# A change to a kernel

A Trainium2 kernel in raw Bass. Each change is traced through the code before it is run; then its result is given, and at the end why.

## The inputs

The reference program's inputs, by name, type and shape:

~~~text
x: float32 [32, 112, 256]
ctx_1024: float32 [32, 375, 256]
g_xattn: float32 [1]
g_ffn: float32 [1]
L0_xattn_Wq: float32 [64, 256]
L0_xattn_bq: float32 [64]
L0_xattn_Wk: float32 [64, 256]
L0_xattn_bk: float32 [64]
L0_xattn_Wv: float32 [256, 256]
L0_xattn_bv: float32 [256]
L0_ffn_Wr: float32 [256, 8]
L0_ffn_norm_w: float32 [8, 256]
L0_ffn_Wg: float32 [8, 256, 512]
L0_ffn_Wu: float32 [8, 256, 512]
L0_ffn_Wd: float32 [8, 512, 256]
L0_ffn_f_norm: float32 [256]
L0_ffn_fWg: float32 [256, 128]
L0_ffn_fWu: float32 [256, 128]
L0_ffn_fWd: float32 [128, 256]
~~~

## The kernel

This version passes the check below. Parts that the changes do not touch are left out, as marked.

~~~python
import numpy as np
import concourse.bass as bass
from concourse import mybir
from contextlib import ExitStack
F32 = mybir.dt.float32
F32R = mybir.dt.float32r
I32 = mybir.dt.int32
U32 = mybir.dt.uint32
ALU = mybir.AluOpType
ACT = mybir.ActivationFunctionType
AX = mybir.AxisListType
B, S, H, C = 32, 112, 256, 375
KC = C // 3
QK = 64
E, F, FB = 8, 512, 128
E2 = E + 2
CAP = 1024
N = B * S
G = 4
UNIT = 256
COLS = E * CAP // 128
FCOLS = 32
TABLE = COLS + FCOLS
UNITS = 40
PAY = 272
W_FB, W_INV, W_NONE = H + E, H + E + 1, H + E + 2
DUMMY = UNIT
LN_EPS, RMS_EPS = 1e-5, 1e-6
class Chain:
    def __init__(self, engine, sem):
        self.engine, self.sem, self.n = engine, sem, 0
    def put(self, ins):
        ins.then_inc(self.sem, 1)
        self.n += 1
    def link(self, ins):
        self.put(ins)
        self.engine.wait_ge(self.sem, self.n)
    def wait(self):
        self.engine.wait_ge(self.sem, self.n)
    def restart(self):
        if self.n:
            self.engine.wait_ge(self.sem, self.n)
            self.engine.sem_clear(self.sem)
            self.n = 0
def settle(engine, sem):
    engine.sem_inc(sem, 1)
class Counts:
    def __init__(self, engine, j):
        self.engine, self.j, self.kept = engine, j, {}
    def __call__(self, a, c):
        if isinstance(self.j, int):
            return a * self.j + c
        if (a, c) not in self.kept:
            self.kept[a, c] = self.engine.snap(self.j * a + c)
        return self.kept[a, c]
    def wait(self, sem, a, c):
        v = self(a, c)
        if not isinstance(v, int) or v > 0:
            self.engine.wait_ge(sem, v)
def build(nc, x, ctx_rows, g2, wqT, bq, wkT, bk, wvT, bv, wr, norms, wg, wu, wd, fwg, fwu, fwd, out):
    stack = ExitStack()
    with stack:
        def sb(name, shape, dt=F32):
            return stack.enter_context(nc.sbuf_tensor(name, shape, dt))
        def sem(name):
            return stack.enter_context(nc.semaphore(name))
        payload = nc.dram_tensor("payload", [N, PAY], F32).ap()
        ident = sb("ident", [128, 128])
        before = sb("before", [S, S])
# ... lines 70 to 79 left out
        zeros = sb("zeros", [128, 2 * H])
        exph = sb("exph", [S, 1])
        gate_copy = sb("gate_copy", [128, 2])
        gates = sb("gates", [128, 2])
# ... lines 84 to 90 left out
        bv_sb = sb("bv_sb", [KC, H])
        x_sb = sb("x_sb", [S, 4, H])
        ctx_sb = sb("ctx_sb", [KC, 4, 3, H])
        stat1 = sb("stat1", [S, 2, 6])
        mv1 = sb("mv1", [S, 2, 2])
        arg1 = sb("arg1", [S, 2, 1])
        rs1 = sb("rs1", [S, 2, 1])
        y_sb = sb("y_sb", [S, 2, H])
        yT = sb("yT", [128, 2, S])
        ctxT = sb("ctxT", [128, 2, C])
# ... lines 101 to 142 left out
        lc = sb("lc", [S, 2, G * 3])
        off = sb("off", [S, G * 3, 128])
        hot_lo = sb("hot_lo", [S, G * 3, 128], F32R)
        hot_col = sb("hot_col", [S, G * 3, TABLE], F32R)
# ... lines 147 to 183 left out
        bank = [stack.enter_context(nc.psum_tensor(f"bank{i}", [128, 512], F32)) for i in range(8)]
# ... lines 185 to 191 left out
        names = ("const_in wts_in w_aff c_gp c_dve c_tanh dve_own act_own pool_own "
                 "st1 rs1_ok y_ok yT_ps c0_ps c1_ps yT_ok c0_ok c1_ok kp_ps qp_ps kp_ok qp_ok s_ps z_ok "
                 "av_ps av_ok o_ps x1_ok st2 rs3_ok h_ok base_ok zs_ok inv_ok inv_rd hT_ps hT_ok lg_ps lg_ok "
                 "top_ok ex_ok pos_ps pos_rd cnt2_ok pos2_ps pos2_rd wd_ok lc_ok hlo_ok hot_ok carried tab_ps tab_ok ext_out "
                 "tot_ps plan_ok rows_ok fill_out raw_gu raw_dn gu_hi gu_split wd_hi wd_split gT_ps gT_hi gT_ok wi_ok hw_ok yo_ok yo_free "
                 "dn_ps settled").split()
# ... lines 198 to 209 left out
        LAST = B // G - 1
        N_CONST = 8
        def groups(engine, body, between=None, before_tail=None, first=0, loop=(2, 7), last=LAST + 3):
            for j in range(first, loop[0]):
                body(j)
            if between:
                between()
            with engine.Fori(loop[0], loop[1]) as j:
                body(j)
            if before_tail:
                before_tail()
            for j in range(loop[1], last):
                body(j)
        def there(j, k, off):
            return not isinstance(j, int) or 0 <= G * j + k + off < B
        def group_there(j, off):
            return not isinstance(j, int) or 0 <= j + off <= LAST
        block = stack.enter_context(nc.Block())
        @block.sync
        def _(sp):
# ... lines 230 to 234 left out
            sp.dma_start(wv_sb[:], wvT.rearrange("(k p) d -> p k d", p=128)).then_inc(s["const_in"], 16)
            def load_x(row, slot):
                sp.dma_start(x_sb[:, slot, :], x[bass.ds(row, S), :]).then_inc(x_in[slot], 16)
            def load_ctx(ctx_row, slot):
                sp.dma_start(ctx_sb[0:S, slot],
                             ctx_rows[bass.ds(ctx_row, 3 * S), :].rearrange("(p c) d -> p c d", c=3)).then_inc(ctx_in[slot], 16)
                sp.dma_start(ctx_sb[S:KC, slot],
                             ctx_rows[bass.ds(ctx_row + 3 * S, C - 3 * S), :].rearrange("(p c) d -> p c d", c=3)).then_inc(ctx_in[slot], 16)
            load_x(0, 0)
            load_ctx(0, 0)
# ... lines 245 to 253 left out
            def load_gate_up(src_g, src_u, src_n, width):
                sp.dma_start(raw_g[:, :, 0:width], src_g).then_inc(s["raw_gu"], 16)
                sp.dma_start(raw_u[:, :, 0:width], src_u).then_inc(s["raw_gu"], 16)
                with nc.allow_non_contiguous_dma(reason="8 B of a norm's weights per row"):
                    sp.dma_start(raw_n[:], src_n).then_inc(s["raw_gu"], 16)
            def expert_gate_up(e):
                load_gate_up(wg[bass.ds(e, 1)].rearrange("o (k p) f -> p (o k) f", p=128),
                             wu[bass.ds(e, 1)].rearrange("o (k p) f -> p (o k) f", p=128),
                             norms[:, bass.ds(e, 1), :].rearrange("p o k -> p (o k)"), F)
            def expert_down(e):
                sp.dma_start(raw_d[:], wd[bass.ds(e, 1)].rearrange("o (k p) d -> p (o k) d", p=128)).then_inc(s["raw_dn"], 16)
            def steps(j):
                n = Counts(sp, j)
                for k in range(4):
                    if there(j, k, 3):
                        n.wait(s["av_ps"], 4, k)
                        load_ctx(G * C * j + (k + 3) * C, (k + 3) % 4)
                        n.wait(s["x1_ok"], 4, k)
                        load_x(G * S * j + (k + 3) * S, (k + 3) % 4)
                    if there(j, k, -1):
                        row = G * S * j + (k - 1) * S
                        p = (k - 1) % 2
                        n.wait(s["h_ok"], 4, k)
                        sp.dma_start(payload[bass.ds(row, S), 0:H], h_sb[:, p, :]).then_inc(h_out[p], 16)
                        n.wait(s["base_ok"], 4, k)
                        sp.dma_start(out[bass.ds(row, S), :], base[:, p, :]).then_inc(base_out[p], 16)
                    if k == 0 and group_there(j, -2):
                        n.wait(s["wd_ok"], 1, -1)
                        with nc.allow_non_contiguous_dma(reason="64 B of weights per token"):
                            sp.dma_start(payload[bass.ds(G * S * (j - 2), G * S), H:PAY].rearrange("(g p) c -> p g c", g=G),
                                         extra[:]).then_inc(s["ext_out"], 16)
            def weights(e):
                if not isinstance(e, int) or e > 0:
                    sp.wait_ge(s["gu_split"], e)
                expert_gate_up(e)
                if not isinstance(e, int) or e > 0:
                    sp.wait_ge(s["wd_split"], e)
                expert_down(e)
# ... lines 292 to 298 left out
            sp.wait_ge(s["wd_split"], E)
            sp.dma_start(raw_d[:, 0, :], fwd).then_inc(s["raw_dn"], 16)
            for p in range(2):
                sp.wait_ge(base_out[p], 16 * B // 2)
        @block.gpsimd
        def _(pool):
            own = Chain(pool, s["pool_own"])
            gp = nc.gpsimd
            own.put(gp.memset(ones[:], 1.0))
            own.put(gp.iota(iota_i[:], [[1, 128]], 0, 0))
            own.put(gp.iota(ids_i[:], [[S, G]], 1 - G * S, 1))
            own.put(gp.iota(dummy_i[:], [[128, 2]], N + 1, 1))
            own.put(gp.memset(exph[:], -0.5))
            own.put(gp.memset(mi3[:], 0.0))
            own.put(gp.memset(extra[:], 0.0))
            own.put(gp.memset(table[:], 0.0))
            own.put(gp.memset(cnt2[:].bitcast(F32), 0.0))
            own.put(gp.memset(carry[:].bitcast(F32), 0.0))
            own.put(gp.memset(carry2[:].bitcast(F32), 0.0))
            own.link(gp.memset(zeros[:], 0.0))
            own.put(gp.affine_select(out=ident[:], in_=ones[:], compare_op=ALU.is_equal, fill=0.0, base=0,
                                     pattern=[[-1, 128]], channel_multiplier=1))
            own.link(gp.affine_select(out=before[:], in_=ones[0:S, 0:S], compare_op=ALU.is_gt, fill=0.0, base=0,
                                      pattern=[[1, S]], channel_multiplier=-1))
            pool.sem_inc(s["c_gp"], 1)
            pool.sem_inc(s["yo_free"], 1)
            pool.sem_inc(s["dn_ps"], 1)
            pool.wait_ge(s["c_tanh"], 3)
            def steps(j):
                n = Counts(pool, j)
                for k in range(4):
                    if there(j, k, 2):
                        p = k % 2
                        n.wait(s["st1"], 4, k + 3)
                        settle(pool, s["settled"])
                        own.link(gp.tensor_scalar(arg1[:, p, :], mv1[:, p, 1:2], 1.0, LN_EPS, ALU.mult, ALU.add))
                        gp.tensor_tensor(rs1[:, p, :], arg1[:, p, :], exph[:], ALU.pow).then_inc(s["rs1_ok"], 1)
                    if there(j, k, 0):
                        n.wait(s["z_ok"], 4, k + 1)
                        n.wait(s["o_ps"], 4, k)
                        own.link(gp.tensor_tensor(zs[:], z_sb[:, k % 2, 0, :], z_sb[:, k % 2, 1, :], ALU.add))
                        gp.tensor_tensor(zs[:], zs[:], z_sb[:, k % 2, 2, :], ALU.add).then_inc(s["zs_ok"], 1)
                    if there(j, k, -1):
                        p = (k - 1) % 2
                        n.wait(s["st2"], 4, k)
                        settle(pool, s["settled"])
                        own.link(gp.tensor_scalar(arg3[:, p, 0:1], mv2[:, p, 1:2], 1.0 + RMS_EPS, RMS_EPS * LN_EPS, ALU.mult, ALU.add))
                        gp.tensor_tensor(rs3[:, p, 0:1], arg3[:, p, 0:1], exph[:], ALU.pow).then_inc(s["rs3_ok"], 1)
                        own.link(gp.tensor_scalar(arg3[:, p, 1:2], mv2[:, p, 1:2], 1.0, LN_EPS, ALU.mult, ALU.add))
                        own.link(gp.tensor_tensor(rs3[:, p, 1:2], arg3[:, p, 1:2], exph[:], ALU.pow))
                        n.wait(s["rs3_ok"], 4, k)
                        own.put(gp.tensor_tensor(rs3[:, p, 2:3], arg3[:, p, 0:1], rs3[:, p, 0:1], ALU.mult))
                        own.put(gp.tensor_tensor(ab[:, p, 2:3], mv2[:, p, 0:1], rs3[:, p, 1:2], ALU.mult))
                        own.link(gp.tensor_scalar(ab[:, p, 0:1], rs3[:, p, 1:2], tg[0:S, 1:2], 1.0, ALU.mult, ALU.add))
                        own.link(gp.tensor_scalar(ab[:, p, 1:2], ab[:, p, 2:3], tg[0:S, 1:2], -1.0, ALU.mult, ALU.mult))
                        n.wait(s["inv_rd"], 4, k - 2)
                        gp.tensor_tensor(inv_t[:, p, :], rs3[:, p, 1:2], rs3[:, p, 2:3], ALU.mult).then_inc(s["inv_ok"], 1)
                        n.wait(base_out[p], 32, 16 * ((k - 1) // 2))
                        settle(pool, s["settled"])
                        gp.tensor_scalar(base[:, p, :], x1[:, p, :], ab[:, p, 0:1], ab[:, p, 1:2], ALU.mult, ALU.add).then_inc(s["base_ok"], 1)
                own.restart()
            for t in range(2):
                pool.wait_ge(s["st1"], t + 1)
                own.link(gp.tensor_scalar(arg1[:, t, :], mv1[:, t, 1:2], 1.0, LN_EPS, ALU.mult, ALU.add))
                gp.tensor_tensor(rs1[:, t, :], arg1[:, t, :], exph[:], ALU.pow).then_inc(s["rs1_ok"], 1)
            own.restart()
            groups(pool, steps)
            pool.wait_ge(s["plan_ok"], 1)
            pool.wait_ge(s["ext_out"], 16 * (B // G))
            pool.wait_ge(s["fill_out"], 16)
            for p in range(2):
                pool.wait_ge(h_out[p], 16 * B // 2)
                pool.wait_ge(base_out[p], 16 * B // 2)
            pool.wait_ge(s["rows_ok"], 1)
            def gather(u, col):
                own.link(gp.tensor_copy(gidx_now[:], gidx[:, bass.ds(col, 2)]))
                for i in range(2):
                    gp.indirect_dma_start(out=hg[:, i, :], out_offset=None, in_=payload,
                                          in_offset=bass.IndirectOffsetOnAxis(ap=gidx_now[:, i:i + 1], axis=0)).then_inc(hg_in[i], 16)
                own.put(gp.tensor_copy(sidx_u[:, bass.ds(u, 1), :].rearrange("p o c -> p (o c)"), sidx[:, bass.ds(col, 2)]))
            def ahead(u, parity):
                col = pool.value_load(ucol[0:1, bass.ds(u + 1, 1)], min_val=0, max_val=TABLE - 2)
                pool.wait_ge(s["wi_ok"], pool.snap(u + 1))
                settle(pool, s["settled"])
                gp.tensor_tensor(hw[:, bass.ds(parity * 2, 2), :], hg[:, :, 0:H], wi_next[:].unsqueeze(2).to_broadcast([128, 2, H]),
                                 ALU.mult).then_inc(s["hw_ok"], 1)
                pool.wait_ge(s["hw_ok"], pool.snap(u + 1))
                pool.wait_ge(s["gT_ps"], pool.snap(u + 1))
                gather(u + 1, col)
            def scatter(u):
                pool.wait_ge(s["yo_ok"], pool.snap(u + 2))
                own.link(gp.tensor_copy(sidx_now[:], sidx_u[:, bass.ds(u, 1), :].rearrange("p o c -> p (o c)")))
                for i in range(2):
                    gp.indirect_dma_start(out=out, out_offset=bass.IndirectOffsetOnAxis(ap=sidx_now[:, i:i + 1], axis=0),
                                          in_=yo[:, i, :], in_offset=None, compute_op=ALU.add).then_inc(added[i], 16)
# ... lines 394 to 413 left out
        def _(act_e):
# ... lines 415 to 419 left out
            sc.activation(bv_sb[:], bv_sb[:], ACT.Copy, scale=tg[0:KC, 0:1]).then_inc(s["c_tanh"], 1)
            def head(n, k, off):
                c = k + off + 1
                n.wait(s["c0_ps"], 4, c)
                sc.activation(ctxT[:, 0, :], ps_c0[:, 0:C], ACT.Copy).then_inc(s["c0_ok"], 1)
                n.wait(s["c1_ps"], 4, c)
                sc.activation(ctxT[:, 1, :], ps_c1[:, 0:C], ACT.Copy).then_inc(s["c1_ok"], 1)
                n.wait(s["yT_ps"], 4, c)
                sc.activation(yT[:], ps_q[:, 0:2 * S].rearrange("p (k q) -> p k q", k=2), ACT.Copy).then_inc(s["yT_ok"], 1)
            def proj(n, k, off):
                c = k + off + 1
                n.wait(s["kp_ps"], 4, c)
                sc.activation(kpT[:], ps_k[0:QK, 0:C], ACT.Identity, bias=bk_sb[:]).then_inc(s["kp_ok"], 1)
                n.wait(s["qp_ps"], 4, c)
                sc.activation(qpT[:], ps_q[0:QK, 2 * S:3 * S], ACT.Identity, bias=bq_sb[:]).then_inc(s["qp_ok"], 1)
            def hot_rows(n, part):
                size = 3
                n.wait(s["lc_ok"], 1, -1)
                n.wait(s["tab_ps"], 1, -2)
                for i in range(part * size, (part + 1) * size):
                    last = sc.activation(off[:, i, :], iota_f[0:S, :], ACT.Abs, scale=-1.0, bias=lc[:, 0, i:i + 1])
                last.then_inc(s["act_own"], 1)
                n.wait(s["act_own"], 4, part - 7)
                sc.activation(hot_lo[:, part * size:(part + 1) * size, :], off[:, part * size:(part + 1) * size, :],
                              ACT.Relu, scale=-1.0, bias=ones[0:S, 0:1]).then_inc(s["hlo_ok"], 1)
            def steps(j):
                n = Counts(act_e, j)
                for k in range(4):
                    if there(j, k, 0):
                        n.wait(s["s_ps"], 4, k + 1)
                        n.wait(s["zs_ok"], 4, k - 1)
                        sc.activation(z_sb[:, k % 2], ps_s[0:KC, 0:3 * S].rearrange("p (c q) -> p c q", c=3),
                                      ACT.Sigmoid, scale=1.0 / float(np.sqrt(QK))).then_inc(s["z_ok"], 1)
                    if there(j, k, -2):
                        n.wait(s["hT_ps"], 4, k - 1)
                        sc.activation(hT[:], ps_v[:, 2 * S:4 * S].rearrange("p (k q) -> p k q", k=2), ACT.Copy).then_inc(s["hT_ok"], 1)
                    if k == 2 and group_there(j, -1):
                        n.wait(s["top_ok"], 1, 0)
                        sc.activation(sg[:, 0, :], expo[:], ACT.Sigmoid)
                        sc.activation(sg[:, 1, :], expo[:], ACT.Sigmoid, scale=-1.0).then_inc(s["ex_ok"], 1)
                    if k < 2 and group_there(j, -2):
                        hot_rows(n, 3 * k)
                    if there(j, k, 0):
                        n.wait(s["av_ps"], 4, k + 1)
                        sc.activation(avT[:], ps_v[:, 0:2 * S].rearrange("p (k q) -> p k q", k=2), ACT.Copy).then_inc(s["av_ok"], 1)
                    if k == 0 and group_there(j, -2):
                        hot_rows(n, 1)
                    if there(j, k, 1):
                        proj(n, k, 1)
                    if k == 0 and group_there(j, -2):
                        hot_rows(n, 2)
                    if there(j, k, 2):
                        head(n, k, 2)
            n = Counts(act_e, 0)
            head(n, -2, 2)
            proj(n, -1, 1)
            head(n, -1, 2)
            def split_gate_up(q, count):
                act_e.wait_ge(s["raw_gu"], count(48))
                for k in range(2):
                    for w, raw in ((wg_sb[q], raw_g), (wu_sb[q], raw_u)):
                        sc.activation(w[:, 0, k, :], raw[:, k, :], ACT.Copy, scale=raw_n[:, k:k + 1]).then_inc(s["gu_hi"], 1)
            def split_down(q, count):
                act_e.wait_ge(s["raw_dn"], count(16))
                sc.activation(wd_sb[q][:, 0], raw_d[:], ACT.Copy).then_inc(s["wd_hi"], 1)
            def split_first():
                split_gate_up(0, lambda m: m)
                split_down(0, lambda m: m)
            groups(act_e, steps, between=split_first)
            act_e.wait_ge(s["plan_ok"], 1)
            def next_hT(u1):
                act_e.wait_ge(s["gT_ps"], u1)
                sc.activation(hgT[:, 0, :], bank[0][:], ACT.Copy).then_inc(s["gT_hi"], 1)
            def unit(g, ft):
                g1 = act_e.snap(g + 1)
                def upper(f):
                    act_e.wait_ge(prod_ok[f], g1)
                    sc.activation(act[:, 0, f, :], prod[:, f, :], ACT.Copy).then_inc(hi_ok[f], 1)
                for f in range(ft):
                    act_e.wait_ge(gu_ps[f], g1)
                    sc.activation(gel[:, f, :], bank[1 + f][:, 0:UNIT], ACT.Gelu).then_inc(gel_ok[f], 1)
                    if f > 0:
                        upper(f - 1)
                upper(ft - 1)
                next_hT(act_e.snap(g + 2))
# ... lines 505 to 516 left out
                        unit(g, 4)
                    split_down(1 - q, count)
                    lo = hi
            lo = act_e.value_load(cum_i[0:1, E:E + 1], min_val=E, max_val=UNITS - 3)
            hi = act_e.value_load(cum_i[0:1, E + 1:E + 2], min_val=E + 1, max_val=UNITS - 3)
            with act_e.Fori(lo, hi) as g:
                unit(g, 1)
        @block.vector
        def _(dve):
            own = Chain(dve, s["dve_own"])
            v = nc.vector
            dve.sem_inc(s["yo_ok"], 1)
            dve.wait_ge(s["c_gp"], 1)
            own.put(v.tensor_copy(before_r[:], before[:]))
            own.put(v.tensor_copy(ones_r[:], ones[0:S, :]))
            own.put(v.tensor_copy(ids[:], ids_i[:]))
            own.put(v.tensor_copy(dummy_f[:], dummy_i[:]))
            own.link(v.tensor_copy(iota_f[:], iota_i[:]))
            own.put(v.tensor_scalar(rev8[:], iota_f[0:S, 0:E], -1.0, float(E), ALU.mult, ALU.add))
            dve.wait_ge(s["c_tanh"], 3)
            own.put(v.tensor_copy(extra[:, :, E:E + 1], tg[0:S, 1:2].unsqueeze(1).to_broadcast([S, G, 1])))
            own.wait()
            dve.sem_inc(s["c_dve"], 1)
            def stats1(n, k, off):
                slot, p = (k + off) % 4, (k + off) % 2
                n.wait(x_in[slot], 16, 16 * ((k + off) // 4 + 1))
                own.link(v.bn_stats(stat1[:, p, :], x_sb[:, slot, :]))
                v.bn_aggr(mv1[:, p, :], stat1[:, p, :]).then_inc(s["st1"], 1)
            def normal1(n, k, off):
                slot, p = (k + off) % 4, (k + off) % 2
                n.wait(s["rs1_ok"], 4, k + off + 1)
                n.wait(s["yT_ps"], 4, k + off - 1)
                v.tensor_scalar(y_sb[:, p, :], x_sb[:, slot, :], mv1[:, p, 0:1], rs1[:, p, :],
                                ALU.subtract, ALU.mult).then_inc(s["y_ok"], 1)
            def top2():
                rev = rev8[:].unsqueeze(1).to_broadcast([S, G, E])
                own.link(v.tensor_reduce(out=m12[:, 0, :], in_=logit[:], axis=AX.X, op=ALU.max))
                src = logit
                for i in range(2):
                    mx = m12[:, i, :].unsqueeze(2).to_broadcast([S, G, E])
                    own.link(v.tensor_tensor(eq[:], src[:], mx, ALU.is_equal))
                    own.link(v.tensor_tensor(eq[:], eq[:], rev, ALU.mult))
                    own.link(v.tensor_reduce(out=mi3[:, :, i], in_=eq[:], axis=AX.X, op=ALU.max))
                    own.link(v.tensor_tensor(oh[:, :, i, :], rev, mi3[:, :, i:i + 1].to_broadcast([S, G, E]), ALU.is_equal))
                    if i == 0:
                        own.link(v.scalar_tensor_tensor(rest[:], oh[:, :, 0, :], -1e30, logit[:], ALU.mult, ALU.add))
                        own.link(v.tensor_reduce(out=m12[:, 1, :], in_=rest[:], axis=AX.X, op=ALU.max))
                        src = rest
                own.link(v.tensor_tensor(rest[:], logit[:], m12[:, 0, :].unsqueeze(2).to_broadcast([S, G, E]), ALU.subtract))
                own.put(v.tensor_tensor(expo[:].rearrange("p (g e) -> p g e", e=E), rest[:],
                                        inv_g[:].unsqueeze(2).to_broadcast([S, G, E]), ALU.mult))
                own.link(v.tensor_copy(extra[:, :, E + 1], inv_g[:]))
                v.tensor_tensor(cnt[:], oh[:, :, 0, :], oh[:, :, 1, :], ALU.add).then_inc(s["top_ok"], 1)
            def carry_on(total, counts, n_e, ok_sem, n):
                own.link(v.tensor_reduce(out=csum[:, 0:n_e], in_=counts[:].bitcast(F32).rearrange("p g e -> p e g"), axis=AX.X, op=ALU.add))
                own.link(v.tensor_tensor(total[:, 0:n_e], total[:, 0:n_e].bitcast(F32), csum[:, 0:n_e], ALU.add))
            def one_pos(n, src, psem, rsem, dst):
                n.wait(s[psem], 1, 0)
                v.tensor_tensor(pm[:], oh[:], src.unsqueeze(2).to_broadcast([S, G, 2, E]), ALU.mult).then_inc(s[rsem], 1)
                n.wait(s[rsem], 1, 0)
                own.link(v.tensor_reduce(out=dst, in_=pm[:], axis=AX.X, op=ALU.add))
            def overflow(n):
                own.link(v.tensor_scalar(drop[:], pos[:], float(CAP), None, ALU.is_ge))
                own.link(v.tensor_reduce(out=ovf[:], in_=drop[:], axis=AX.X, op=ALU.max))
                own.link(v.tensor_scalar(keep[:], ovf[:], -1.0, 1.0, ALU.mult, ALU.add))
                own.put(v.tensor_copy(cnt2[:, :, E:E + 1], ovf[:].unsqueeze(2)))
                v.tensor_tensor(cnt2[:, :, 0:E], cnt[:].bitcast(F32), keep[:].unsqueeze(2).to_broadcast([S, G, E]),
                                ALU.mult).then_inc(s["cnt2_ok"], 1)
                own.wait()
                n.wait(s["cnt2_ok"], 1, 0)
            def slots(n):
                own.put(v.tensor_scalar(pen[:, :, 0:2], ovf[:].unsqueeze(2).to_broadcast([S, G, 2]), 16384.0, float(E * CAP), ALU.mult, ALU.add))
                own.put(v.tensor_scalar(pen[:, :, 2:3], keep[:].unsqueeze(2), 16384.0, float(E * CAP), ALU.mult, ALU.add))
                own.link(v.scalar_tensor_tensor(cpos[:], mi3[:], -float(CAP), cpos[:], ALU.mult, ALU.add))
                own.link(v.tensor_tensor(slot_i[:].rearrange("p (g c) -> p g c", c=3), cpos[:], pen[:], ALU.add))
                own.put(v.tensor_single_scalar(lc_i[:, 0, :], slot_i[:], 127, ALU.bitwise_and))
                own.link(v.tensor_single_scalar(lc_i[:, 1, :], slot_i[:], 7, ALU.logical_shift_right))
                v.tensor_copy(lc[:], lc_i[:]).then_inc(s["lc_ok"], 1)
            def weights(n):
                n.wait(s["ex_ok"], 1, 0)
                own.link(v.reciprocal(ex[:], sg[:, 1, :]))
                own.link(v.tensor_tensor(ex[:], ex[:], sg[:, 0, :], ALU.mult))
                exv = ex[:].rearrange("p (g e) -> p g e", e=E)
                own.put(v.tensor_tensor(wnum[:], exv, cnt2[:, :, 0:E].bitcast(F32), ALU.mult))
                own.link(v.tensor_reduce(out=den[:, 0, :], in_=exv, axis=AX.X, op=ALU.add))
                own.link(v.reciprocal(den[:, 1, :], den[:, 0, :]))
                own.link(v.tensor_scalar(den[:, 0, :], den[:, 1, :], tg[0:S, 1:2], None, ALU.mult))
                v.tensor_tensor(extra[:, :, 0:E], wnum[:], den[:, 0, :].unsqueeze(2).to_broadcast([S, G, E]),
                                ALU.mult).then_inc(s["wd_ok"], 1)
            def hots(n, part):
                for i in part:
                    ins = v.tensor_scalar(hot_col[:, i, :], iota_f[0:S, 0:TABLE], lc[:, 1, i:i + 1], ids[:, i // 3:i // 3 + 1],
                                          ALU.is_equal, ALU.mult)
                    if i < G * 3 - 1:
                        own.put(ins)
                    else:
                        ins.then_inc(s["hot_ok"], 1)
            def add_table(n):
                n.wait(s["tab_ps"], 1, -1)
                v.tensor_tensor(table[:], table[:], r_tab, ALU.add).then_inc(s["tab_ok"], 1)
            def next_ids(n):
                own.link(v.tensor_scalar(ids[:], ids[:], float(G * S), None, ALU.add))
            def steps(j):
                n = Counts(dve, j)
                tail = isinstance(j, int) and j > LAST
                for k in range(4):
                    if there(j, k, 2):
                        stats1(n, k, 2)
                    if there(j, k, -1):
                        p, slot = (k - 1) % 2, (k - 1) % 4
                        n.wait(s["o_ps"], 4, k)
                        n.wait(s["base_ok"], 4, k - 2)
                        v.tensor_tensor(x1[:, p, :], ps_o[0:S, 0:H], x_sb[:, slot, :], ALU.add).then_inc(s["x1_ok"], 1)
                        n.wait(s["x1_ok"], 4, k)
                        own.link(v.bn_stats(stat2[:, p, :], x1[:, p, :]))
                        v.bn_aggr(mv2[:, p, :], stat2[:, p, :]).then_inc(s["st2"], 1)
                        if k == 0 and tail:
                            n.wait(s["lc_ok"], 1, -1)
                            next_ids(n)
                            hots(n, range(0, 4))
                    if k == 1 and group_there(j, -2) and not tail:
                        add_table(n)
                    if k == 2 and group_there(j, -1):
                        one_pos(n, r_pos, "pos_ps", "pos_rd", pos[:])
                        overflow(n)
                    if k == 3 and group_there(j, -1):
                        n.wait(s["pos2_ps"], 1, 0)
                        own.put(v.tensor_copy(cpos[:, :, 2:3], r_pos2[:, :, E:E + 1]))
                        one_pos(n, r_pos2[:, :, 0:E], "pos2_ps", "pos2_rd", cpos[:, :, 0:2])
                    if there(j, k, 2):
                        normal1(n, k, 2)
                    if there(j, k, -1):
                        n.wait(s["rs3_ok"], 4, k)
                        n.wait(h_out[p], 32, 16 * ((k - 1) // 2))
                        v.tensor_scalar(h_sb[:, p, :], x1[:, p, :], mv2[:, p, 0:1], rs3[:, p, 0:1],
                                        ALU.subtract, ALU.mult).then_inc(s["h_ok"], 1)
                    if k == 2 and group_there(j, -1):
                        carry_on(carry, cnt, E, None, n)
                    if k == 3 and group_there(j, -1):
                        slots(n)
                        carry_on(carry2, cnt2, E2, None, n)
                        if tail:
                            dve.sem_inc(s["carried"], 1)
                            dve.wait_ge(s["lc_ok"], B // G)
                            next_ids(n)
                            hots(n, range(3 * G))
                        weights(n)
                    if k == 0 and group_there(j, -2) and not tail:
                        n.wait(s["lc_ok"], 1, -1)
                        next_ids(n)
                        hots(n, range(3 * G))
                    if there(j, k, -2):
                        p = k % 2
                        n.wait(s["inv_ok"], 4, k - 1)
                        v.tensor_copy(inv_g[:, (k - 2) % 4:(k - 2) % 4 + 1], inv_t[:, p, :]).then_inc(s["inv_rd"], 1)
                        n.wait(s["lg_ps"], 4, k - 1)
                        v.tensor_copy(logit[:, (k - 2) % 4, :], r_logit).then_inc(s["lg_ok"], 1)
                        if k == 0 and tail:
                            hots(n, range(4, 3 * G))
                    if k == 1 and group_there(j, -1):
                        n.wait(s["lg_ok"], 4, k - 1)
                        n.wait(s["inv_rd"], 4, k - 1)
                        n.wait(s["ext_out"], 16, -16)
                        top2()
                        if tail:
                            add_table(n)
                own.restart()
            n = Counts(dve, 0)
            stats1(n, -2, 2)
            stats1(n, -1, 2)
            normal1(n, -2, 2)
            normal1(n, -1, 2)
            own.restart()
            def split_gate_up(q, count):
                for k in range(2):
                    for i, (w, raw) in enumerate(((wg_sb[q], raw_g), (wu_sb[q], raw_u))):
                        dve.wait_ge(s["gu_hi"], count(4, 2 * k + i - 3))
                        last = v.scalar_tensor_tensor(w[:, 1, k, :], raw[:, k, :], raw_n[:, k:k + 1],
                                                      w[:, 0, k, :].bitcast(F32), ALU.mult, ALU.subtract)
                        if (k, i) != (1, 1):
                            own.put(last)
                own.wait()
                last.then_inc(s["gu_split"], 1)
            def split_down(q, count):
                dve.wait_ge(s["wd_hi"], count(1, 0))
                v.tensor_tensor(wd_sb[q][:, 1], raw_d[:], wd_sb[q][:, 0].bitcast(F32), ALU.subtract).then_inc(s["wd_split"], 1)
            def split_first():
                split_gate_up(0, lambda m, c: m + c)
                split_down(0, lambda m, c: m + c)
                own.restart()
            groups(dve, steps, between=split_first, last=LAST + 2)
            dve.wait_ge(s["tot_ps"], 1)
            own.link(v.tensor_scalar(tot_i[:], r_tot[:, 0:E + 1], float(UNIT - 1), None, ALU.add))
            own.link(v.tensor_single_scalar(tot_i[:], tot_i[:], 8, ALU.logical_shift_right))
            own.link(v.tensor_scalar(nun[:], tot_i[:], 1.0, None, ALU.max))
            own.put(v.memset(cum[:], 0.0))
            own.wait()
            for e in range(E + 1):
                own.link(v.tensor_tensor(cum[:, e + 1:e + 2], cum[:, e:e + 1], nun[:, e:e + 1], ALU.add))
            own.put(v.tensor_copy(cum_i[:], cum[:]))
# ... lines 717 to 722 left out
            dve.sem_inc(s["plan_ok"], 1)
            add_table(Counts(dve, LAST + 2))
            dve.wait_ge(s["tab_ok"], B // G)
            own.put(v.tensor_scalar(gidx[:], table[:], 1.0, -1.0, ALU.max, ALU.add))
            own.link(v.tensor_scalar(empty[:], table[:], 0.0, None, ALU.is_equal))
# ... lines 728 to 732 left out
            own.put(v.tensor_scalar(uhot[:, :, 0:1], begun[:, :, 0:1], -1.0, 1.0, ALU.mult, ALU.add))
            own.link(v.tensor_tensor(uhot[:, :, 1:E + 1], begun[:, :, 0:E], begun[:, :, 1:E + 1], ALU.subtract))
            own.restart()
            def weights_of(u, u16):
                for i in range(2):
                    dve.wait_ge(hg_in[i], u16)
                own.link(v.tensor_tensor(w9[:], hg[:, :, H:W_FB + 1], uhot[:, bass.ds(u, 1), :].to_broadcast([128, 2, E + 1]), ALU.mult))
                own.put(v.tensor_reduce(out=w_next[:], in_=w9[:], axis=AX.X, op=ALU.add))
                own.link(v.tensor_reduce(out=w_exp[:], in_=w9[:, :, 0:E], axis=AX.X, op=ALU.add))
                v.tensor_tensor(wi_next[:], w_exp[:], hg[:, :, W_INV], ALU.mult).then_inc(s["wi_ok"], 1)
            def next_hT(u1):
                dve.wait_ge(s["gT_hi"], u1)
                v.tensor_tensor(hgT[:, 1, :], bank[0][:], hgT[:, 0, :].bitcast(F32), ALU.subtract).then_inc(s["gT_ok"], 1)
            def unit(g, ft):
                g1 = dve.snap(g + 1)
                g2 = dve.snap(g + 2)
                def product(f):
                    dve.wait_ge(gel_ok[f], g1)
                    v.tensor_tensor(prod[:, f, :], gel[:, f, :], bank[1 + f][:, UNIT:2 * UNIT], ALU.mult).then_inc(prod_ok[f], 1)
                def lower(f):
                    dve.wait_ge(hi_ok[f], g1)
                    v.tensor_tensor(act[:, 1, f, :], prod[:, f, :], act[:, 0, f, :].bitcast(F32), ALU.subtract).then_inc(act_ok[f], 1)
                for f in range(ft):
                    product(f)
                    if f > 0:
                        lower(f - 1)
                    if f == min(2, ft - 1):
                        weights_of(g + 1, dve.snap(g * 16 + 32))
                lower(ft - 1)
# ... lines 762 to 797 left out
        def _(pe):
            t = nc.tensor
            def mm(o, l, r, first, last):
                return t.matmul(o, l, r, start=first, stop=last)
            def transposes(n, k, off):
                slot, p, c = (k + off) % 4, (k + off) % 2, k + off + 1
                n.wait(ctx_in[slot], 32, 32 * ((k + off) // 4 + 1))
                for h, bk_ in enumerate((ps_c0, ps_c1)):
                    n.wait(s[f"c{h}_ok"], 4, c - 1)
                    for i in range(3):
                        last = t.transpose(bk_[:, i * KC:(i + 1) * KC], ctx_sb[:, slot, i, h * 128:(h + 1) * 128], ident[0:KC, 0:KC])
                    last.then_inc(s[f"c{h}_ps"], 1)
                n.wait(s["y_ok"], 4, c)
                n.wait(s["qp_ok"], 4, c - 1)
                for h in range(2):
                    last = t.transpose(ps_q[:, h * S:(h + 1) * S], y_sb[:, p, h * 128:(h + 1) * 128], ident[0:S, 0:S])
                last.then_inc(s["yT_ps"], 1)
            def projections(n, k, off):
                c = k + off + 1
                n.wait(s["c0_ok"], 4, c)
                n.wait(s["c1_ok"], 4, c)
                n.wait(s["kp_ok"], 4, c - 1)
                for h in range(2):
                    last = mm(ps_k[0:QK, 0:C], wk_sb[:, h, :], ctxT[:, h, :], h == 0, h == 1)
                last.then_inc(s["kp_ps"], 1)
                n.wait(s["yT_ok"], 4, c)
                for h in range(2):
                    last = mm(ps_q[0:QK, 2 * S:3 * S], wq_sb[:, h, :], yT[:, h, :], h == 0, h == 1)
                last.then_inc(s["qp_ps"], 1)
            def ranks(n, dst, counts, total, n_e, ok, ps):
                n.wait(s[ok], 1, 0)
                mm(dst, before_r[:], counts[:], True, False)
                for i in range(G - 1):
                    mm(dst[:, i + 1:G, :], ones_r[:, 0:S], counts[:, i, :].unsqueeze(1).to_broadcast([S, G - 1 - i, n_e]), False, False)
                mm(dst, ones_r[:, 0:S], total[:, 0:n_e].unsqueeze(1).to_broadcast([S, G, n_e]), False, True).then_inc(s[ps], 1)
            def table_part(n):
                n.wait(s["hot_ok"], 1, -1)
                n.wait(s["hlo_ok"], 4, -4)
                for i in range(3 * G):
                    last = mm(r_tab, hot_lo[:, i, :], hot_col[:, i, :], i == 0, i == 3 * G - 1)
                last.then_inc(s["tab_ps"], 1)
            def steps(j):
                n = Counts(pe, j)
                tail = isinstance(j, int) and j == LAST + 1
                for k in range(4):
                    if there(j, k, 0):
                        n.wait(s["kp_ok"], 4, k + 1)
                        n.wait(s["qp_ok"], 4, k + 1)
                        n.wait(s["z_ok"], 4, k)
                        for i in range(3):
                            last = mm(ps_s[0:KC, i * S:(i + 1) * S], kpT[:, i * KC:(i + 1) * KC], qpT[:], True, True)
                        last.then_inc(s["s_ps"], 1)
                    if there(j, k, -2):
                        p = k % 2
                        n.wait(s["h_ok"], 4, k - 1)
                        n.wait(s["av_ok"], 4, k if there(j, k, -1) else k - 1)
                        for h in range(2):
                            last = t.transpose(ps_v[:, (2 + h) * S:(3 + h) * S], h_sb[:, p, h * 128:(h + 1) * 128], ident[0:S, 0:S])
                        last.then_inc(s["hT_ps"], 1)
                    if there(j, k, -1):
                        p = (k - 1) % 2
                        n.wait(s["av_ok"], 4, k)
                        n.wait(s["x1_ok"], 4, k - 1)
                        for h in range(2):
                            mm(ps_o[0:S, 0:H], avT[:, h, :], wv_sb[:, h, :], h == 0, False)
                        n.wait(s["zs_ok"], 4, k)
                        mm(ps_o[0:S, 0:H], zs[:], bv_sb[:], False, True).then_inc(s["o_ps"], 1)
                    if there(j, k, 0):
                        slot = k % 4
                        n.wait(s["z_ok"], 4, k + 1)
                        n.wait(s["hT_ok"], 4, k - 1)
                        for h in range(2):
                            for i in range(3):
                                last = mm(ps_v[:, h * S:(h + 1) * S], ctx_sb[:, slot, i, h * 128:(h + 1) * 128],
                                          z_sb[:, k % 2, i, :], i == 0, i == 2)
                        last.then_inc(s["av_ps"], 1)
                    if k > 0 and group_there(j, -2 if k == 1 else -1):
                        n.wait(s["lg_ok"], 4, min(k - 2, B - 4 * j) if isinstance(j, int) else k - 2)
                    if k == 1 and group_there(j, -2) and not tail:
                        table_part(n)
                    if k == 2 and group_there(j, -1):
                        ranks(n, r_pos, cnt, carry, E, "top_ok", "pos_ps")
                    if k == 3 and group_there(j, -1):
                        ranks(n, r_pos2, cnt2, carry2, E2, "cnt2_ok", "pos2_ps")
                        if tail:
                            pe.wait_ge(s["carried"], 1)
                            mm(r_tot[:, 0:E + 1], ones[0:S, :], carry2[:, 0:E + 1].bitcast(F32), True, True).then_inc(s["tot_ps"], 1)
                    if there(j, k, 1):
                        projections(n, k, 1)
                    if there(j, k, -2):
                        n.wait(s["hT_ok"], 4, k - 1)
                        n.wait(s["lg_ok"], 4, k - 2)
                        if k == 1 and group_there(j, -2) and not tail:
                            n.wait(s["tab_ok"], 1, -1)
                        if k == 2 and group_there(j, -1):
                            n.wait(s["pos_rd"], 1, 0)
                        if k == 3 and group_there(j, -1):
                            n.wait(s["pos2_rd"], 1, 0)
                        for h in range(2):
                            last = mm(r_logit, hT[:, h, :], wr_sb[:, h, :], h == 0, h == 1)
                        last.then_inc(s["lg_ps"], 1)
                    if tail and k == 1:
                        pe.wait_ge(s["lg_ok"], B)
                        table_part(n)
                        pe.wait_ge(s["tab_ok"], LAST)
                    if there(j, k, 2):
                        transposes(n, k, 2)
            pe.wait_ge(s["c_dve"], 1)
            pe.wait_ge(s["c_tanh"], 3)
            n = Counts(pe, 0)
            transposes(n, -2, 2)
            projections(n, -1, 1)
            transposes(n, -1, 2)
            groups(pe, steps)
            pe.wait_ge(s["plan_ok"], 1)
            def next_hT(u16):
                for i in range(2):
                    pe.wait_ge(hg_in[i], u16)
                    for h in range(2):
                        last = t.transpose(bank[0][:, h * UNIT + i * 128:h * UNIT + (i + 1) * 128],
                                           hg[:, i, h * 128:(h + 1) * 128], ident[:])
                last.then_inc(s["gT_ps"], 1)
            def unit(g, e1, ft, q):
                g1 = pe.snap(g + 1)
                parts = ((0, 0), (0, 1), (1, 0))
                pe.wait_ge(s["gT_ok"], g1)
                for f in range(ft):
                    for i, w in enumerate((wg_sb[q], wu_sb[q])):
                        for h in range(2):
                            for a, b in parts:
                                last = mm(bank[1 + f][:, i * UNIT:(i + 1) * UNIT], w[:, a, h, f * 128:(f + 1) * 128], hgT[:, b, h * UNIT:(h + 1) * UNIT],
                                          h == 0 and (a, b) == (0, 0), h == 1 and (a, b) == (1, 0))
                    last.then_inc(gu_ps[f], 1)
                pe.wait_ge(s["yo_ok"], g1)
                pe.wait_ge(s["wd_split"], e1)
                for f in range(ft):
                    pe.wait_ge(act_ok[f], g1)
                    for i in range(2):
                        for a, b in parts:
                            last = mm(bank[5 + i][:, 0:H], act[:, a, f, i * 128:(i + 1) * 128], wd_sb[q][:, b, f, :],
                                      f == 0 and (a, b) == (0, 0), f == ft - 1 and (a, b) == (1, 0))
                    if f == ft - 1:
                        last.then_inc(s["dn_ps"], 1)
                    if f == 0:
                        next_hT(pe.snap(g * 16 + 32))
            next_hT(16)
            with pe.Fori(0, E // 2) as i2:
                for q in range(2):
                    if q == 0:
                        lo = pe.value_load(cum_i[0:1, bass.ds(i2 * 2, 1)], min_val=0, max_val=UNITS - 3)
                    hi = pe.value_load(cum_i[0:1, bass.ds(i2 * 2 + (q + 1), 1)], min_val=1, max_val=UNITS - 3)
                    e1 = pe.snap(i2 * 2 + (q + 1))
                    pe.wait_ge(s["gu_split"], e1)
                    settle(pe, s["settled"])
                    with pe.Fori(lo, hi) as g:
                        unit(g, e1, 4, q)
                    lo = hi
            lo = pe.value_load(cum_i[0:1, E:E + 1], min_val=E, max_val=UNITS - 3)
            hi = pe.value_load(cum_i[0:1, E + 1:E + 2], min_val=E + 1, max_val=UNITS - 3)
            pe.wait_ge(s["gu_split"], E + 1)
            settle(pe, s["settled"])
            with pe.Fori(lo, hi) as g:
                unit(g, E + 1, 1, 0)
def kernel(**inputs):
# ... lines 962 to 980 left out
    args = [nc.dram_tensor(k, v.shape, mybir.dt.from_np(v.dtype), kind="ExternalInput").ap() for k, v in arrays.items()]
    out = nc.dram_tensor("out", [N + DUMMY, H], F32, kind="ExternalOutput").ap()
# ... lines 983 to 986 left out
~~~

## The check

Each version is built for the chip and then run in the instruction-level simulator with its race detector on. The run must end, and the outputs must be finite and agree with the reference within bounds. A version can fail by a data race, a semaphore race, a deadlock, NaN or inf, wrong values, a read of memory that it has not written, or a refusal by the build. The simulator fills memory that was never written with NaN and refuses most reads of bytes that still belong to an earlier tile. The race detector takes semaphore waits and drains, with what follows from them, as order. Queue order serves between TensorE's matmuls and transposes, except in the row-tile case below; on another engine it does not order a compute instruction's write after an earlier compute instruction's read, whatever the distance. It also counts as data races, when nothing orders them, two engines on one PSUM bank and 32-partition quadrant, reads included; two matmuls from different row tiles of one tiling mode into one bank and quadrant; and two Pool instructions in which different Q7 cores both read or both write the same 16 partitions, the cores being counted from each operand's start partition. A wait on an engine's compute instruction covers its earlier compute instructions. Most reads of SBUF or PSUM bytes last written under another tensor's name are refused, padding included.

## Change 1, to the kernel above

~~~diff
--- before.py
+++ after.py
@@ -324,6 +324,12 @@
             pool.sem_inc(s["yo_free"], 1)
             pool.sem_inc(s["dn_ps"], 1)
             pool.wait_ge(s["c_tanh"], 3)
+            def normal1(n, k, off):
+                slot, p = (k + off) % 4, (k + off) % 2
+                n.wait(s["yT_ps"], 4, k + off - 1)
+                own.wait()
+                gp.tensor_scalar(y_sb[:, p, :], x_sb[:, slot, :], mv1[:, p, 0:1], rs1[:, p, :],
+                                 ALU.subtract, ALU.mult).then_inc(s["y_ok"], 1)
             def steps(j):
                 n = Counts(pool, j)
                 for k in range(4):
@@ -332,12 +338,14 @@
                         n.wait(s["st1"], 4, k + 3)
                         settle(pool, s["settled"])
                         own.link(gp.tensor_scalar(arg1[:, p, :], mv1[:, p, 1:2], 1.0, LN_EPS, ALU.mult, ALU.add))
-                        gp.tensor_tensor(rs1[:, p, :], arg1[:, p, :], exph[:], ALU.pow).then_inc(s["rs1_ok"], 1)
+                        own.put(gp.tensor_tensor(rs1[:, p, :], arg1[:, p, :], exph[:], ALU.pow))
                     if there(j, k, 0):
                         n.wait(s["z_ok"], 4, k + 1)
                         n.wait(s["o_ps"], 4, k)
                         own.link(gp.tensor_tensor(zs[:], z_sb[:, k % 2, 0, :], z_sb[:, k % 2, 1, :], ALU.add))
                         gp.tensor_tensor(zs[:], zs[:], z_sb[:, k % 2, 2, :], ALU.add).then_inc(s["zs_ok"], 1)
+                    if there(j, k, 2):
+                        normal1(n, k, 2)
                     if there(j, k, -1):
                         p = (k - 1) % 2
                         n.wait(s["st2"], 4, k)
@@ -360,7 +368,8 @@
             for t in range(2):
                 pool.wait_ge(s["st1"], t + 1)
                 own.link(gp.tensor_scalar(arg1[:, t, :], mv1[:, t, 1:2], 1.0, LN_EPS, ALU.mult, ALU.add))
-                gp.tensor_tensor(rs1[:, t, :], arg1[:, t, :], exph[:], ALU.pow).then_inc(s["rs1_ok"], 1)
+                own.link(gp.tensor_tensor(rs1[:, t, :], arg1[:, t, :], exph[:], ALU.pow))
+                normal1(Counts(pool, 0), t - 2, 2)
             own.restart()
             groups(pool, steps)
             pool.wait_ge(s["plan_ok"], 1)
@@ -542,12 +551,6 @@
                 n.wait(x_in[slot], 16, 16 * ((k + off) // 4 + 1))
                 own.link(v.bn_stats(stat1[:, p, :], x_sb[:, slot, :]))
                 v.bn_aggr(mv1[:, p, :], stat1[:, p, :]).then_inc(s["st1"], 1)
-            def normal1(n, k, off):
-                slot, p = (k + off) % 4, (k + off) % 2
-                n.wait(s["rs1_ok"], 4, k + off + 1)
-                n.wait(s["yT_ps"], 4, k + off - 1)
-                v.tensor_scalar(y_sb[:, p, :], x_sb[:, slot, :], mv1[:, p, 0:1], rs1[:, p, :],
-                                ALU.subtract, ALU.mult).then_inc(s["y_ok"], 1)
             def top2():
                 rev = rev8[:].unsqueeze(1).to_broadcast([S, G, E])
                 own.link(v.tensor_reduce(out=m12[:, 0, :], in_=logit[:], axis=AX.X, op=ALU.max))
@@ -643,8 +646,6 @@
                         n.wait(s["pos2_ps"], 1, 0)
                         own.put(v.tensor_copy(cpos[:, :, 2:3], r_pos2[:, :, E:E + 1]))
                         one_pos(n, r_pos2[:, :, 0:E], "pos2_ps", "pos2_rd", cpos[:, :, 0:2])
-                    if there(j, k, 2):
-                        normal1(n, k, 2)
                     if there(j, k, -1):
                         n.wait(s["rs3_ok"], 4, k)
                         n.wait(h_out[p], 32, 16 * ((k - 1) // 2))
@@ -684,8 +685,6 @@
             n = Counts(dve, 0)
             stats1(n, -2, 2)
             stats1(n, -1, 2)
-            normal1(n, -2, 2)
-            normal1(n, -1, 2)
             own.restart()
             def split_gate_up(q, count):
                 for k in range(2):
~~~

### Trace

1. Hunks in order.
 - Pool gains `normal1(n, k, off)`. It waits on `yT_ps` and `own`, reads `x_sb`, `mv1`, `rs1`, writes `y_sb`, and increments `y_ok`.
 - Pool `steps`: the `ALU.pow` into `rs1[:, p, :]` now increments `pool_own` (by `own.put`) instead of `rs1_ok`. `normal1(n, k, 2)` is called after the `zs` block.
 - Pool prologue: the pow is linked, then `normal1(Counts(pool, 0), t - 2, 2)` runs for rows 0 and 1.
 - Vector loses the definition of `normal1`, its call in `steps`, and its two prologue calls. The waits `n.wait(s["rs1_ok"], 4, k + off + 1)` and `n.wait(s["yT_ps"], 4, k + off - 1)` leave the Vector stream with them.

2. Legality. `gp.tensor_scalar(y_sb..., x_sb..., mv1[:, p, 0:1], rs1[:, p, :], ALU.subtract, ALU.mult)` has only SBUF operands, all F32, with two F32 [S,1] scalars. GpSimd cannot reach PSUM, as the Trainium skill's PSUM page states, and no operand lies there. Every operand starts at partition 0, so the Q7 core split is the same for producer and consumer. This has the same form as the Pool's `base` instruction.

3. Are the Pool's inputs ready? For row 0 the Pool waits `st1 >= 1`. Vector raised that with `bn_aggr`, after its own wait on `x_in[0] >= 16`, so `x_sb[:, 0, :]` and `mv1[:, 0, :]` have landed. `rs1` is awaited by `own.link` in the prologue and by `own.wait()` in `normal1` during the steps. At j=0, k=0 the Pool waits `st1 >= 3` for row 2; at j=3, k=1 it waits 16 for row 15; at j=7, k=1 it waits 32 for row 31. The rows agree.

4. Does `y_sb` get overwritten while TensorE still transposes it? Row 2 (slot 0) waits `yT_ps >= 1`, which is the transpose of row 0; row 15 waits 14, which covers row 13; row 31 waits 30. Rows 0 and 1 need no wait. TensorE waits `y_ok >= c`, and c is row + 1, so each of the 32 increments comes before its reader. This closes on `n.wait(s["yT_ps"], 4, k + off - 1)`.

5. Does removing Vector's reads of `x_sb` let the SP reload a slot too early? The SP loads row k+3 into the slot of row k-1 after `x1_ok >= k`. That Vector add waited on `o_ps >= k`. The attention product behind it came after TensorE's transposes of row k-1, which waited on the Pool's `y_ok`. The Pool read of `x_sb` is therefore before the reload.

6. Can the new position of `normal1` deadlock? At step t the Pool needs `z_ok >= t+1` and `o_ps >= t` before it produces y of row t+2. TensorE issues the scores of row t and the output product of row t-1 early in step t; it waits for `y_ok` of row t+2 only in `transposes` at the end of that step. The output product needs `zs_ok >= t`, which the Pool raised in step t-1. The transpose the Pool needs (`yT_ps >= t+1`) was issued in step t-2. Vector's `stats1` for row t+2 opens its step t and needs no y. There is no cycle, and the printed code has no wait left on `rs1_ok`.

7. `rs1` and `arg1` reuse within the Pool. The pow for row 2 writes `rs1[:, 0, :]`, which `normal1` read for row 0. Between them the prologue for row 1 performs `own.link`, and a wait on a later Pool instruction covers earlier ones. For row 3 the links of step 0 cover `normal1` of row 1. In later steps `o_ps >= t-1` at step t-1 follows transposes of row t, hence `normal1` of row t. This closes on those waits.

8. `mv1` reuse is the cross-engine case: Vector writes `mv1[:, p, :]` for row R, while the Pool reads the values of row R-2 from the same slot. What orders Vector after the Pool now? Previously Vector's `normal1` waited `rs1_ok` for row R-2, so the Pool's read of the variance had finished, and the mean was read by Vector itself.
 Middle trip: Vector at step r writes row r+2. At step r-1 it waited `n.wait(s["o_ps"], 4, k)`, that is `o_ps >= r-1`. TensorE raises that at step r-1, after its step r-2 transposes of row r, which waited `y_ok >= r+1`. The Pool's `normal1` of row r is then complete. For r=13 this is `o_ps >= 12`, after `y_ok >= 14`. The steady state is ordered.

9. First trips of the same pair. At j=0, k=0, `stats1(n, 0, 2)` handles row 2: slot 2, p=0. Its only wait before the statistics is `n.wait(x_in[slot], 16, 16 * ((k + off) // 4 + 1))`, i.e. `x_in[2] >= 16`. Then `v.bn_aggr(mv1[:, p, :], stat1[:, p, :])` rewrites `mv1[:, 0, :]`. Before it, Vector has run `stats1` for rows 0 and 1 and `own.restart()`, which waits only on Vector's own semaphore. The Pool meanwhile reads `mv1[:, 0, 1:2]` for `arg1[:, 0, :]` and `mv1[:, 0, 0:1]` in `normal1` for row 0. Vector performs no wait on any semaphore that follows those reads.

10. Could the load of row 2 carry the order? Its issue falls in the SP lines left out (245 to 253), so the test moves to row 3. The printed SP step j=0, k=0 waits `av_ps` at 0, then `x1_ok` at 0; `Counts.wait` emits nothing for 0. It then loads row 3 into slot 3. Vector at k=1 runs `stats1(n, 1, 2)` first, waiting only `x_in[3] >= 16`, and writes `mv1[:, 1, :]`. The `o_ps >= 1` wait at k=1 stands after `stats1`. At k=0 `there(0, 0, -1)` is false and the group blocks are absent, so step 0 waits on nothing from the Pool. The Pool's `normal1` for row 1 reads `mv1[:, 1, 0:1]`. No printed wait orders that read before Vector's write. From k=2, row 4 is covered by `o_ps >= 1`, by step 8.

11. `stat1` is written and read by Vector alone. Row 1's linked `bn_stats` covers the `bn_aggr` of row 0, and row 2's linked `bn_stats` covers the `bn_aggr` of row 1, before each slot is rewritten. The fault is confined to `mv1` at the start.

12. Forecast: Vector's `bn_aggr` of row 2, and likewise of row 3, writes `mv1` with no order after the Pool's reads of rows 0 and 1. The removed `rs1_ok` wait held that order. The race detector works from semaphore order, so it should report this whatever the timing, and before any value is compared. The left-out SP lines would have to hold a wait reaching the Pool to change this. No deadlock, build or semaphore fault was found ahead of it.

Verdict before the run: it fails with a data race (chance of passing: 6 in 100).

### Result

The version failed with a data race.

~~~text
RaceCondition: Single-core race (core 0)
WRITE(mv1) without proper synchronization with prior op READ(mv1) which is Pool instruction #20, but this WRITE is only synchronized with Pool instructions through #19.
Prior Instruction I-409 :  PL TensorScalarPtr wait:S[st1]>=1 out=[dt.float32@arg1_set:[[2, 112], [1, 1]]] in=[dt.float32@mv1_set+1:[[4, 112], [1, 1]], 1, 0.00001] op0=AluOpType.mult reverse0=False op1=AluOpType.add reverse1=False apply_transpose=False is_tensor_scalar_addr=False is_scalar_tensor_tensor=False is_tensor_tensor_scan=False negate_second_output=False  update:S[pool_own]++1
Current Instruction I-1854 : DVE BNStatsAggregate wait:S[dve_own]>=1 out=[dt.float32@mv1_set:[[4, 112], [1, 2]]] in=[dt.float32@stat1_set:[[12, 112], [1, 6]]]  update:S[st1]++1
~~~

## Trying a fix

Steps 9 and 12 found it: Pool instruction #20, I-409, is the row 0 variance read waiting `st1`>=1, and I-1854 is Vector's `bn_aggr` for row 2, synchronized only through #19. The repair needs a Vector wait on `y_ok`; step 10's row 3 needs it too.

~~~diff
--- before.py
+++ after.py
@@ -549,4 +549,5 @@
             def stats1(n, k, off):
                 slot, p = (k + off) % 4, (k + off) % 2
+                n.wait(s["y_ok"], 4, k + off - 1)
                 n.wait(x_in[slot], 16, 16 * ((k + off) // 4 + 1))
                 own.link(v.bn_stats(stat1[:, p, :], x_sb[:, slot, :]))
~~~

For row R the wait is `y_ok` >= R-1, which follows the Pool's variance and mean reads of row R-2; rows 0 and 1 emit none. Rows 2 and 3 need only the Pool's prologue, and later rows are already implied by `o_ps`, so no cycle appears. The count `(4, k + 1)` was used by the removed `yT_ps` wait. The remaining risk is a second fault hidden behind the first, or one resting on left-out lines. Chance of passing: 88 in 100.

The patched version passed the check.

The pass confirms that the `y_ok` wait ended the reported race and that no second fault hid behind it in the simulator; the patched version was not run on a chip. The patch cures the fault and keeps `normal1` on the Pool. It also holds back `bn_stats`, which does not touch `mv1`; the wait could stand just before `bn_aggr` instead, which was not run. The wait need not be on `y_ok`: a Vector wait on `yT_ps` at the same count, which TensorE raises after its own wait on `y_ok`, would order the write too (not run). Row 3's share was not tested alone.

## Why change 1 failed

The rule that decides the case is that a write must be ordered after another engine's earlier read of the same bytes, by semaphore waits or drains and what follows from them. It comes from the check's race detector. Before the change, Vector's own `normal1` waited on `rs1_ok` after the Pool's variance read and read the mean itself, a read that the wait on the linked `bn_stats` before the next `bn_aggr` covered, so both slots were protected before their first reuse.

The Trainium skill's architecture overview calls unsynchronised access by independent engines a real hazard: on a chip row 0 could be normalised with row 2's statistics, if Vector got ahead (not run).

The trace in hindsight. The forecast was right, and steps 9 and 10 decided it. Step 10 left the order behind row 2's load to SP lines not printed; the message settles that nothing there ordered the Pool's variance read before Vector's write. The race on slot 1, row 3 against row 1, is not named by the message: it rests on the printed waits of step 10 and on the left-out SP lines holding no wait that reaches the Pool's reads of `mv1` for row 1, and the patched version orders that pair in any case with `y_ok` at 2. Step 8's steady state recounts correctly, so the patched version's wait adds no order there, though no run tested it without that wait.

To carry over. When a reader of a double-buffered tile moves to another engine, list the waits that leave the writer's stream with it, and test the first reuse of each slot, where the waits that cover the steady state may not yet have been reached.
